# A change to a kernel

A Trainium2 kernel in raw Bass. Each change is traced through the code before it is run; then its result is given, and at the end why.

## The reference

~~~python
import numpy as np
import jax
import jax.numpy as jnp
def _softmax(x, axis=-1):
    return jax.nn.softmax(x, axis=axis)
def _gelu(x):
    return jax.nn.gelu(x, approximate=True)
def _silu(x):
    return jax.nn.silu(x)
def _sigmoid(x):
    return jax.nn.sigmoid(x)
def _layernorm(x, axis=-1, eps=1e-05):
    m = jnp.mean(x, axis=axis, keepdims=True)
    v = jnp.var(x, axis=axis, keepdims=True)
    return (x - m) / jnp.sqrt(v + eps)
def _scatter_add(tgt, idx, src, axis=0):
    return tgt.at[idx].add(src)
def _segment_sum(src, seg, n):
    return jax.ops.segment_sum(src, seg, n)
kernel_name = 'mk_xattn_ffn_d1_seqx_r8_0f091e'
def setup_inputs(seed: int=0):
    np.random.seed(seed)
    _w = jnp.asarray
    def _rec_inputs():
        import jax
        import jax.numpy as jnp
        _rk = jax.random.key(seed)
        x = 0.0002417 + 0.9998 * jax.random.normal(jax.random.fold_in(_rk, 1), (2, 512, 128), jnp.float32)
        _lenS = 512 - jax.random.randint(jax.random.fold_in(_rk, 7), (2,), 0, max(1, 512 // 4) + 1, jnp.int32)
        _lenS2 = 77 - jax.random.randint(jax.random.fold_in(_rk, 8), (2,), 0, max(1, 77 // 4) + 1, jnp.int32)
        _ctx_1024P = jax.random.normal(jax.random.fold_in(_rk, 11), (2, 16, 128), jnp.float32)
        _ctx_1024c = jax.random.dirichlet(jax.random.fold_in(_rk, 511), 0.3 * jnp.ones((16,), jnp.float32), (2, 77))
        _ctx_1024t = jnp.einsum('bsk,bkd->bsd', _ctx_1024c, _ctx_1024P)
        _ctx_1024t = _ctx_1024t * jax.lax.rsqrt(jnp.mean(jnp.square(_ctx_1024t)) + 1e-12) * 0.953939
        ctx_1024 = 7.22013e-05 + 1.00017 * (_ctx_1024t + 0.3 * jax.random.normal(jax.random.fold_in(_rk, 611), (2, 77, 128), jnp.float32))
        _validS = jnp.arange(512)[None, :] < _lenS[:, None]
        _validS2 = jnp.arange(77)[None, :] < _lenS2[:, None]
        _causal = jnp.tril(jnp.ones((512, 512), dtype=bool))
        mask_Bx1xSxS2_ik1 = jnp.where(jnp.broadcast_to(_validS2[:, None, None, :], (2, 1, 512, 77)), 1, 0).astype(jnp.int32)
        return (x, ctx_1024, mask_Bx1xSxS2_ik1)
    x, ctx_1024, mask_Bx1xSxS2_ik1 = _rec_inputs()
    def _L0_xattn_setup():
        import jax, jax.numpy as jnp
        import numpy as np
        EMBED = 128
        HEADS = 16
        HEAD_DIM = EMBED // HEADS
        B, S = (4, 256)
        key = jax.random.key(seed)
        ks = jax.random.split(key, 9)
        inp = {'values': jax.random.normal(ks[0], (B, S, EMBED), jnp.float32), 'keys': jax.random.normal(ks[1], (B, S, EMBED), jnp.float32), 'queries': jax.random.normal(ks[2], (B, S, EMBED), jnp.float32), 'mask': jax.random.randint(ks[3], (B, 1, S, S), 0, 2, jnp.int32), 'Wv': jax.random.normal(ks[4], (HEAD_DIM, HEAD_DIM), jnp.float32) / np.sqrt(HEAD_DIM), 'Wk': jax.random.normal(ks[5], (HEAD_DIM, HEAD_DIM), jnp.float32) / np.sqrt(HEAD_DIM), 'Wq': jax.random.normal(ks[6], (HEAD_DIM, HEAD_DIM), jnp.float32) / np.sqrt(HEAD_DIM), 'Wo': jax.random.normal(ks[7], (EMBED, EMBED), jnp.float32) / np.sqrt(EMBED), 'bo': jax.random.normal(ks[8], (EMBED,), jnp.float32) * 0.01}
        return inp
    _L0_xattn_all = _L0_xattn_setup()
    _L0_xattn_in = {k: v for k, v in _L0_xattn_all.items() if k in ('Wv', 'Wk', 'Wq', 'Wo', 'bo')}
    del _L0_xattn_all
    def _L0_ffn_setup():
        import jax, jax.numpy as jnp
        import numpy as np
        TOP_K = 2
        def _mlp(x, w_fc, w_proj):
            return jnp.square(jax.nn.relu(x @ w_fc.T)) @ w_proj.T
        key = jax.random.key(seed)
        ks = jax.random.split(key, 6)
        B, S, D, E = (4, 256, 128, 8)
        d_ff = 4 * D
        x = jax.random.normal(ks[0], (B, S, D), dtype=jnp.float32)
        router_w = jax.random.normal(ks[1], (E, D), dtype=jnp.float32) * 0.02
        w_fc = jax.random.normal(ks[2], (E, d_ff, D), dtype=jnp.float32) * 0.02
        w_proj = jax.random.normal(ks[3], (E, D, d_ff), dtype=jnp.float32) * 0.02
        shared_fc = jax.random.normal(ks[4], (d_ff, D), dtype=jnp.float32) * 0.02
        shared_proj = jax.random.normal(ks[5], (D, d_ff), dtype=jnp.float32) * 0.02
        return {'x': x, 'router_w': router_w, 'w_fc': w_fc, 'w_proj': w_proj, 'shared_fc': shared_fc, 'shared_proj': shared_proj}
    _L0_ffn_all = _L0_ffn_setup()
    _L0_ffn_in = {k: v for k, v in _L0_ffn_all.items() if k in ('router_w', 'w_fc', 'w_proj', 'shared_fc', 'shared_proj')}
    del _L0_ffn_all
    return {'x': x, 'ctx_1024': ctx_1024, 'mask_Bx1xSxS2_ik1': mask_Bx1xSxS2_ik1, 'L0_xattn_Wv': _L0_xattn_in['Wv'], 'L0_xattn_Wk': _L0_xattn_in['Wk'], 'L0_xattn_Wq': _L0_xattn_in['Wq'], 'L0_xattn_Wo': _L0_xattn_in['Wo'], 'L0_xattn_bo': _L0_xattn_in['bo'], 'L0_ffn_router_w': _L0_ffn_in['router_w'], 'L0_ffn_w_fc': _L0_ffn_in['w_fc'], 'L0_ffn_w_proj': _L0_ffn_in['w_proj'], 'L0_ffn_shared_fc': _L0_ffn_in['shared_fc'], 'L0_ffn_shared_proj': _L0_ffn_in['shared_proj']}
def reference(x, ctx_1024, mask_Bx1xSxS2_ik1, L0_xattn_Wv, L0_xattn_Wk, L0_xattn_Wq, L0_xattn_Wo, L0_xattn_bo, L0_ffn_router_w, L0_ffn_w_fc, L0_ffn_w_proj, L0_ffn_shared_fc, L0_ffn_shared_proj):
    import jax
    import jax.numpy as jnp
    def _L0_xattn_ref(values, keys, queries, mask, Wv, Wk, Wq, Wo, bo):
        import jax, jax.numpy as jnp
        import numpy as np
        EMBED = 128
        HEADS = 16
        HEAD_DIM = EMBED // HEADS
        B, S = (4, 256)
        N, q_len = (queries.shape[0], queries.shape[1])
        v_len, k_len = (values.shape[1], keys.shape[1])
        v = values.reshape(N, v_len, HEADS, HEAD_DIM)
        k = keys.reshape(N, k_len, HEADS, HEAD_DIM)
        q = queries.reshape(N, q_len, HEADS, HEAD_DIM)
        v = jnp.einsum('nlhd,ed->nlhe', v, Wv)
        k = jnp.einsum('nlhd,ed->nlhe', k, Wk)
        q = jnp.einsum('nlhd,ed->nlhe', q, Wq)
        energy = jnp.einsum('nqhd,nkhd->nhqk', q, k)
        energy = jnp.where(mask == 0, jnp.float32(-1e+20), energy)
        attention = jax.nn.softmax(energy / np.sqrt(EMBED).astype(np.float32), axis=3)
        out = jnp.einsum('nhql,nlhd->nqhd', attention, v).reshape(N, q_len, EMBED)
        return out @ Wo.T + bo
    def _L0_ffn_ref(x, router_w, w_fc, w_proj, shared_fc, shared_proj):
        import jax, jax.numpy as jnp
        import numpy as np
        TOP_K = 2
        def _mlp(x, w_fc, w_proj):
            return jnp.square(jax.nn.relu(x @ w_fc.T)) @ w_proj.T
        B, S, D = x.shape
        E = router_w.shape[0]
        T = B * S
        flat = x.reshape(T, D)
        logits = flat @ router_w.T
        probs = jax.nn.softmax(logits.astype(jnp.float32), axis=-1)
        topk_p, topk_i = jax.lax.top_k(probs, TOP_K)
        topk_w = (topk_p / jnp.maximum(topk_p.sum(-1, keepdims=True), 1e-09)).astype(flat.dtype)
        combine = jnp.zeros((T, E), dtype=flat.dtype)
        combine = combine.at[jnp.arange(T)[:, None], topk_i].add(topk_w)
        out = jnp.zeros_like(flat)
        for e in range(E):
            out = out + _mlp(flat, w_fc[e], w_proj[e]) * combine[:, e:e + 1]
        out = out + _mlp(flat, shared_fc, shared_proj)
        return out.reshape(B, S, D)
    x = x + _L0_xattn_ref(ctx_1024, ctx_1024, _layernorm(x, axis=-1), mask_Bx1xSxS2_ik1, L0_xattn_Wv, L0_xattn_Wk, L0_xattn_Wq, L0_xattn_Wo, L0_xattn_bo)
    x = x + _L0_ffn_ref(_layernorm(x, axis=-1), L0_ffn_router_w, L0_ffn_w_fc, L0_ffn_w_proj, L0_ffn_shared_fc, L0_ffn_shared_proj)
    return x
_drawn_inputs = setup_inputs
def setup_inputs(seed=0):
    import zlib
    import numpy as np
    out = dict(_drawn_inputs(seed))
    spreads = {}
    factors = {'L0_xattn_bo': 5.91,
     'L0_ffn_router_w': 3.577,
     'L0_ffn_w_fc': 3.433,
     'L0_ffn_w_proj': 3.087,
     'L0_ffn_shared_fc': 2.922}
    for name, (base, spread) in spreads.items():
        noise = np.random.default_rng([zlib.crc32(name.encode()), seed]).standard_normal(out[name].shape)
        drawn = base * np.exp(spread * noise) if base else spread * noise
        out[name] = jnp.asarray(drawn.astype(out[name].dtype))
    for name, factor in factors.items():
        out[name] = (out[name] * factor).astype(out[name].dtype)
    return out
~~~

## The kernel

This version passes the check below. Parts that the changes do not touch are left out, as marked.

~~~python
from contextlib import ExitStack
import concourse.bass as bass
from concourse import mybir
F32 = mybir.dt.float32
F32R = mybir.dt.float32r
BF16 = mybir.dt.bfloat16
I32 = mybir.dt.int32
U32 = mybir.dt.uint32
ALU = mybir.AluOpType
ACT = mybir.ActivationFunctionType
AX_X = mybir.AxisListType.X
P = 128
B, S, D = 2, 512, 128
NT = B * S // P
TB = S // P
H, HD = 16, 8
SK = 77
SKP = 80
UH = H // 2
JH = 4
NU = NT * 2
UPB = TB * 2
CH = UH * SKP // P
NE = 8
NN = NE + 1
FF = 512
FT = FF // P
TOPK = 2
TLAG = 3
PNR = 4
WARM = 9
EPS = 1e-5
# ... lines 33 to 52 stand in the diff
        def sb(name, shape, dt):
            return ctx.enter_context(nc.sbuf_tensor(name, shape, dt))
        def sem(name):
            return ctx.enter_context(nc.semaphore(name))
        slots_dram = nc.dram_tensor("slots_dram", (NTILE * P, ROW), F32).ap()
        y_dram = nc.dram_tensor("y_dram", (TOPK * B * S, D), F32).ap()
        x_area = sb("x_area", [P, 3 * NT * D], F32)
# ... lines 60 to 66 stand in the diff
        wo_sb = sb("wo_sb", [P, D + NE], F32)
        bo_sb = sb("bo_sb", [P, D], F32)
        ident = sb("ident", [P, P], F32)
# ... lines 70 to 82 left out
        k_t = sb("k_t", [P, B * SK], F32)
        v_t = sb("v_t", [P, B, SK], F32)
        vblk_t = sb("vblk_t", [P, B, H, SKP], F32)
# ... lines 86 to 92 stand in the diff
        s_sum = sb("s_sum", [P, 2, UH], F32)
        s_rec = sb("s_rec", [P, 2, UH], F32)
        p_area = sb("p_area", [P, 4 * UH * SK + 2 * CH * S], F32)
# ... lines 96 to 103 stand in the diff
        rows = sb("rows", [P, NT, TOPK, ROW], F32)
        empty = sb("empty", [P, ROW], F32)
        ints = sb("ints", [P, 64], I32)
        iota_e = sb("iota_e", [P, NE], F32)
# ... lines 108 to 114 stand in the diff
        top = sb("top", [P, B, TB, NE], F32)
        top_at = sb("top_at", [P, B, TB, NE], U32)
        gap = sb("gap", [P, B, TB], F32)
        gap_exp = sb("gap_exp", [P, B, TB], F32)
        w_den = sb("w_den", [P, B, TB], F32)
        sel = sb("sel", [P, B, TOPK, TB, NE], BF16)
        sel_sum = sb("sel_sum", [P, B, NE], BF16)
# ... lines 122 to 148 stand in the diff
        PROB_BANK = (4, 5)
        PV_BANK, MISC_BANK = 6, 7
        X_BANK = (6, 7, 4, 5)
# ... lines 152 to 157 stand in the diff
        w_in = [sem(f"w_in{n}") for n in range(NN)]
# ... lines 159 to 165 stand in the diff
            "ident_ready", "const_ready", "bd_ready", "head_ready"))
        bias_ready, xbo_ready, vblk_t_ready = sem("bias_ready"), sem("xbo_ready"), sem("vblk_t_ready")
        var_ready, rstd_ready, xn_ready = sem("var_ready"), sem("rstd_ready"), sem("xn_ready")
        xt_done, xn_hi_done, xn_lo_done = sem("xt_done"), sem("xn_hi_done"), sem("xn_lo_done")
        kv_done, kv_read, kq_done, kq_split, warm_ready = (sem(n) for n in (
            "kv_done", "kv_read", "kq_done", "kq_split", "warm_ready"))
        kblk_ready = [[sem(f"kblk_ready{b}{half}") for half in range(2)] for b in range(B)]
        vt_done, vblk_ready = sem("vt_done"), sem("vblk_ready")
        score_done, max_done, sub_done, exp_done, sum_done, rec_done, norm_done = (sem(n) for n in (
            "score_done", "max_done", "sub_done", "exp_done", "sum_done", "rec_done", "norm_done"))
        pt_done, pt_read, pv_half, attn_read, proj_o = (sem(n) for n in (
            "pt_done", "pt_read", "pv_half", "attn_read", "proj_o"))
        x2_done, xt2_done, xn2_read = sem("x2_done"), sem("xt2_done"), sem("xn2_read")
        empty_ready, table_ready = sem("empty_ready"), sem("table_ready")
        logit_done, gap_done, gap_exp_done, sel_done, sel_sum_done = (sem(n) for n in (
            "logit_done", "gap_done", "gap_exp_done", "sel_done", "sel_sum_done"))
        rank_done, weight_done, copy_done, slot_done, net_done = (sem(n) for n in (
            "rank_done", "weight_done", "copy_done", "slot_done", "net_done"))
        up_done, relu_done, square_done, down_done = (sem(n) for n in (
            "up_done", "relu_done", "square_done", "down_done"))
        base_done, y_read, xgt_done, xgt_read, total_done = (sem(n) for n in (
            "base_done", "y_read", "xgt_done", "xgt_read", "total_done"))
        def at_least(eng, s, n):
            if n > 0:
                eng.wait_ge(s, n)
        def heads_of(bank):
            return ps[:, bank, 0:JH * SK].rearrange("p (j k) -> p j k", k=SK)
        def key_blocks(eng, dst, src, b, half):
            heads = slice(half * UH, half * UH + UH)
            eng.wait_ge(kq_split, 2)
            eng.tensor_tensor(dst[:, b, heads, :],
                              src[:, b, :].bitcast(F32).unsqueeze(1).broadcast_to([P, UH, SK]),
# ... lines 198 to 215 stand in the diff
        block = ctx.enter_context(nc.Block())
        @block.sync
        def _(sp):
            x_v = x.rearrange("(t p) d -> p t d", p=P)
            sp.dma_start(x_sb[:, 0:TB, :], x_v[:, 0:TB, :]).then_inc(x_in[0], 16)
            sp.dma_start(ctx_sb[:, :], ctx_t).then_inc(ctx_in, 16)
# ... lines 222 to 225 left out
            sp.dma_start(x_sb[:, TB:NT, :], x_v[:, TB:NT, :]).then_inc(x_in[1], 16)
            sp.dma_start(wo_sb[:, :], wo_r).then_inc(wo_in, 16)
            sp.dma_start(bo_sb[:, :], bo.partition_broadcast(P)).then_inc(bo_in, 16)
            sp.wait_ge(empty_ready, 1)
            sp.dma_start(slots_dram.rearrange("(i p) c -> p i c", p=P),
                         empty[:, :].unsqueeze(1).broadcast_to([P, NTILE, ROW])).then_inc(slots_set, 16)
# ... lines 232 to 249 stand in the diff
            sp.wait_ge(total_done, 1)
            sp.dma_start(out_v[:, 0:TB, :], x2[:, 0:TB, :]).then_inc(out_done, 16)
            sp.wait_ge(out_done, 16 * 2)
        @block.gpsimd
        def _(pool):
            steps = [0]
            def link(ins):
                steps[0] += 1
                ins.then_inc(pool_step, 1)
                pool.wait_ge(pool_step, steps[0])
            link(pool.memset(head_mask[:, :], 1.0))
            link(pool.affine_select(out=head_mask[:, :], in_=head_mask[:, :], compare_op=ALU.is_ge, fill=0.0,
                                    base=0, pattern=[[-HD, H]], channel_multiplier=1))
            pool.affine_select(out=head_mask[:, :], in_=head_mask[:, :], compare_op=ALU.is_ge, fill=0.0,
                               base=HD - 1, pattern=[[HD, H]], channel_multiplier=-1).then_inc(head_ready, 1)
            link(pool.memset(ident[:, :], 0.0))
            pool.affine_select(out=ident[:, :], in_=ident[:, :], compare_op=ALU.not_equal, fill=1.0,
                               base=0, pattern=[[-1, P]], channel_multiplier=1).then_inc(ident_ready, 1)
# ... lines 268 to 289 left out
            def normalise(k):
                pool.wait_ge(rec_done, k + 1)
                at_least(pool, pt_done, 2 * (k - PNR + 1))
                pool.tensor_tensor(prob_n[:, k % PNR, :, 0:SK], prob[:, k % 2, :, :],
                                   s_rec[:, k % 2, :].unsqueeze(2).broadcast_to([P, UH, SK]),
                                   ALU.mult).then_inc(norm_done, 1)
            def add_bias(b):
                pool.wait_ge(bo_in, 16)
                pool.wait_ge(x_in[b], 16)
                tiles = slice(b * TB, (b + 1) * TB)
# ... lines 300 to 302 left out
            def v_blocks(b):
                pool.wait_ge(kv_read, 2)
                pool.tensor_tensor(vblk_t[:, b, :, 0:SK], v_t[:, b, :].unsqueeze(1).broadcast_to([P, H, SK]),
                                   head_mask[:, :].unsqueeze(2).broadcast_to([P, H, SK]),
                                   ALU.mult).then_inc(vblk_t_ready, 1)
            def tables():
                pool.iota(ints[:, 0:16], pattern=[[1024, TOPK], [P, NT]], base=0, channel_multiplier=1)
# ... lines 310 to 330 stand in the diff
                                        base=-1, pattern=[[1, P]], channel_multiplier=-1))
                pool.tensor_copy(upper[:, :], upper_f).then_inc(table_ready, 1)
            v_blocks(0)
# ... lines 334 to 349 left out
            def send_rows(b, first, last):
                pool.wait_ge(slots_set, 16)
                pool.wait_ge(weight_done, b + 1)
                pool.wait_ge(copy_done, b + 1)
                pool.wait_ge(slot_done, b + 1)
                for i in range(first, last):
# ... lines 356 to 362 stand in the diff
            send_rows(1, 0, TOPK * TB)
            for i in range(NTILE):
# ... lines 365 to 372 stand in the diff
                          bass.AP(tensor=small.tensor, offset=0, ap=[[0, H], [SMALL, HD], [1, SMALL]]))\
                .then_inc(small_in, 16)
            act.wait_ge(kv_done, 1)
            act.activation(k_t[:, :], ps[:, PROB_BANK[0], 0:B * SK], ACT.Copy).then_inc(kv_read, 1)
            act.activation(v_t[:, :, :].rearrange("p b k -> p (b k)"),
                           ps[:, PROB_BANK[0], 256:256 + B * SK], ACT.Copy).then_inc(kv_read, 1)
            act.wait_ge(kq_done, 1)
            act.activation(kq_hi[:, :, :], ps[:, PROB_BANK[1], 0:B * SK].rearrange("p (b k) -> p b k", k=SK),
                           ACT.Copy).then_inc(kq_split, 1)
# ... lines 382 to 385 left out
            def spread_keys(dst, src, b, half):
                act.wait_ge(kq_split, 2)
                for head in range(half * UH, half * UH + UH):
                    last = act.activation(dst[:, b, head, :], src[:, b, :].bitcast(F32), ACT.Copy,
# ... lines 390 to 424 left out
            for k in range(NU + TLAG):
# ... lines 426 to 441 left out
                if k == 5:
                    act.wait_ge(xt_done, NT)
                    act.activation(xn_hi[:, 1, :], ps[:, PV_BANK, :], ACT.Copy).then_inc(xn_hi_done, 1)
# ... lines 445 to 449 left out
            def relu(u):
                act.wait_ge(up_done, u + 1)
                at_least(act, square_done, u - RSLOTS + 1)
                act.activation(r[:, u % RSLOTS, :], ps[:, UP_BANK[u % UPBANKS], :], ACT.Relu).then_inc(relu_done, 1)
# ... lines 454 to 484 stand in the diff
        @block.vector
        def _(dve):
            steps = [0]
            def step(ins):
                steps[0] += 1
                ins.then_inc(dve_step, 1)
            def link(ins):
                step(ins)
                dve.wait_ge(dve_step, steps[0])
            def layer_norm_stats(which, src, g):
                for t in range(g * TB, (g + 1) * TB):
                    last = dve.bn_stats(stats[:, which, t, :], src[:, t, :])
                link(last)
                for t in range(g * TB, (g + 1) * TB):
                    last = dve.bn_aggr(mv[:, which, t, :], stats[:, which, t, :])
                link(last)
                dve.tensor_scalar(var_eps[:, which, g * TB:(g + 1) * TB], mv[:, which, g * TB:(g + 1) * TB, 1],
                                  EPS, None, ALU.add).then_inc(var_ready, 1)
# ... lines 503 to 555 left out
            def route(b):
                dve.wait_ge(logit_done, b + 1)
                logits = ps[:, MISC_BANK, 0:TB * NE].rearrange("p (t e) -> p t e", e=NE)
                for t in range(TB):
                    last = dve.max(top[:, b, t, :], logits[:, t, :])
                link(last)
                for t in range(TB):
                    last = dve.max_index(top_at[:, b, t, :], top[:, b, t, :], logits[:, t, :])
# ... lines 564 to 570 left out
                dve.tensor_tensor(gap[:, b, :], top[:, b, :, 1], top[:, b, :, 0], ALU.subtract).then_inc(gap_done, 1)
                dve.wait_ge(sel_done, b + 1)
                with nc.allow_low_precision("counts of at most eight"):
# ... lines 574 to 580 stand in the diff
                link(dve.tensor_scalar(w_den[:, b, :], gap_exp[:, b, :], 1.0, None, ALU.add))
                link(dve.reciprocal(rows[:, tiles, 0, WT], w_den[:, b, :]))
                dve.tensor_tensor(rows[:, tiles, 1, WT], gap_exp[:, b, :], rows[:, tiles, 0, WT], ALU.mult)\
                    .then_inc(weight_done, 1)
            def over_tiles(a):
                return a.unsqueeze(1).broadcast_to([P, TB, NE])
            def assign(b):
                dve.wait_ge(rank_done, b + 1)
# ... lines 589 to 638 stand in the diff
                    layer_norm_stats(0, x_sb, 1)
                if k < NU:
# ... lines 641 to 649 left out
                if k == 6:
                    dve.wait_ge(xn_hi_done, TB + 1)
                    dve.tensor_tensor(xn_lo[:, 1, :], ps[:, PV_BANK, :], xn_hi[:, 1, :].bitcast(F32),
                                      ALU.subtract).then_inc(xn_lo_done, 1)
                if k == 14:
                    residual(0)
                    layer_norm_stats(1, x2, 0)
                if k == 15:
                    layer_norm_apply(2, 1, x2, xn2, 0)
# ... lines 659 to 678 stand in the diff
            for u in range(1, FT):
# ... lines 680 to 691 stand in the diff
                link(dve.tensor_tensor(x2[:, tiles, :], x2[:, tiles, :], y_in[:, 0, tiles, :], ALU.add))
                dve.tensor_tensor(x2[:, tiles, :], x2[:, tiles, :], y_in[:, 1, tiles, :], ALU.add)\
                    .then_inc(total_done, 1)
        @block.tensor
        def _(pe):
# ... lines 697 to 701 left out
            def keep_warm(count):
                for _ in range(count):
                    pe.matmul(ps[:, 3, :], lhsT=warm[:, 0:P], rhs=warm[:, :], start=True, stop=True)
# ... lines 705 to 766 left out
            def pv(b, c):
# ... lines 768 to 773 left out
                ins = pe.matmul(ps[:, PV_BANK, :], lhsT=vblk[:, b * 2 * CH + c, :],
# ... lines 775 to 777 left out
            def project_out(b):
# ... lines 779 to 784 left out
                for t in range(TB):
                    last = pe.matmul(ps[:, MISC_BANK, t * P:(t + 1) * P], lhsT=attn_t[:, t * P:(t + 1) * P],
                                     rhs=wo_sb[:, 0:D], start=True, stop=True)
                last.then_inc(proj_o, 1)
            xn2 = rows[:, :, 0, 0:D]
            def logits(b):
                pe.wait_ge(xn2_read, b + 1)
                for t in range(TB):
                    last = pe.matmul(ps[:, MISC_BANK, t * NE:(t + 1) * NE],
                                     lhsT=xn2_t[:, b, t * P:(t + 1) * P],
                                     rhs=wo_sb[:, D:D + NE], start=True, stop=True)
                last.then_inc(logit_done, 1)
            def ranks(b):
                pe.wait_ge(sel_done, b + 1)
                first = True
                for k in range(TOPK):
                    pe.matmul(rank_ps(), lhsT=upper[:, :], rhs=sel[:, b, k, :, :], start=first, stop=False)
                    first = False
# ... lines 803 to 816 stand in the diff
            for k in range(NU + TLAG):
                if k < NU:
# ... lines 819 to 823 left out
                if 4 <= k < 9:
# ... lines 825 to 833 left out
                    for j in range(4):
                        c = 4 * c0 + j
                        last = pe.transpose(ps[:, MISC_BANK, j * P:(j + 1) * P], flat[:, c * P:(c + 1) * P],
                                            ident[:, :])
                    last.then_inc(vt_done, 1)
# ... lines 839 to 848 left out
                    transpose_x(2, xn2, 0, MISC_BANK, xt2_done)
                if k == 16:
# ... lines 851 to 860 stand in the diff
                    at_least(pe, relu_done, u - UPBANKS + 1)
                    pe.matmul(ps[:, UP_BANK[u % UPBANKS], :], lhsT=w[:, 0, f * P:(f + 1) * P], rhs=xn2_t[:, b, :],
# ... lines 863 to 875 stand in the diff
            def transpose_group(g):
                pe.wait_ge(xg_in[g], 16)
                at_least(pe, xgt_read, g - 1)
                if g == 0:
                    pe.wait_ge(pt_read, 2 * NU)
                if g == 1:
                    pe.wait_ge(attn_read, B)
                for i in tiles_of(g):
                    last = pe.transpose(ps[:, XT_BANK[g % 2], i % GROUP * P:(i % GROUP + 1) * P], xg[:, i, 0:D],
# ... lines 885 to 909 stand in the diff
                    last = pe.matmul(ps[:, Y_BANK[i % 2], 0:D], lhsT=hid[:, u % HSLOTS, f * P:(f + 1) * P],
                                     rhs=wt[:, FF + f * P:FF + (f + 1) * P], start=(f == 0), stop=(f == FT - 1))
                last.then_inc(down_done, 1)
# ... lines 913 to 917 left out
            transpose_x(3, xn2, 1, MISC_BANK, xt2_done)
            logits(1)
# ... lines 920 to 938 stand in the diff
    import concourse.bacc as bacc
    from concourse.bass_utils import run_bass_kernel_spmd
# ... lines 941 to 962 left out
~~~

## The check

Each version is built for the chip and then run in the instruction-level simulator with its race detector on. The run must end, and the outputs must be finite and agree with the reference within bounds. A version can fail by a data race, a semaphore race, a deadlock, NaN or inf, wrong values, a read of memory that it has not written, or a refusal by the build. The simulator fills memory that was never written with NaN and refuses most reads of bytes that still belong to an earlier tile.

## Change 1, to the kernel above

~~~diff
--- before.py
+++ after.py
@@ -33,20 +33,21 @@
 MASKED = -1e20
 SCALE = 1.0 / float(D) ** 0.5
 SMALL = 3 * HD
-NDYN = (TOPK * B * S) // P - 1
-NTILE = NE + NDYN
+NDYN = (TOPK * S) // P - 1
+TPH = NE + NDYN
+NTILE = B * TPH
 ROW = D + 4
 ID, WT = D, D + 1
 SKIP = 4095
-NSPARE = NDYN - NE
 GROUP = 4
-NG = -(-NTILE // GROUP)
-NSH = B * FT
+GPH = -(-TPH // GROUP)
+NG = B * GPH
 HSLOTS = 8
 RSLOTS = 4
+YSLOTS = 3 * NT
+XSLOTS = 20
 UPBANKS = 3
 SENT_FIRST = 5
-WARM_TILES = 28
 def xattn_moe(nc, x, ctx_t, mask, small, wo_r, bo, w_all, out):
     ctx = ExitStack()
     with ctx:
@@ -60,7 +61,7 @@
         x_sb = x_area[:, 0:NT * D].rearrange("p (t d) -> p t d", d=D)
         xn = x_area[:, NT * D:2 * NT * D].rearrange("p (t d) -> p t d", d=D)
         x_bo = x_area[:, 2 * NT * D:3 * NT * D].rearrange("p (t d) -> p t d", d=D)
-        y_sb = x_area[:, 0:NTILE * D].rearrange("p (i d) -> p i d", d=D)
+        y_sb = x_area[:, :].rearrange("p (i d) -> p i d", d=D)
         ctx_sb = sb("ctx_sb", [P, B * SK], F32)
         mask_sb = sb("mask_sb", [P, NT, SK], I32)
         small_sb = sb("small_sb", [P, SMALL], F32)
@@ -86,7 +87,7 @@
         kq_hi = sb("kq_hi", [P, B, SK], F32R)
         kq_lo = sb("kq_lo", [P, B, SK], F32R)
         mask_bias = sb("mask_bias", [P, NT, SK], BF16)
-        v_area = sb("v_area", [P, NTILE * P], F32)
+        v_area = sb("v_area", [P, XSLOTS * P], F32)
         vblk = v_area[:, 0:B * 2 * CH * P].rearrange("p (c q) -> p c q", q=P)
         xg_t = v_area[:, :].rearrange("p (i q) -> p i q", q=P)
         s_max = sb("s_max", [P, 2, UH], F32)
@@ -96,8 +97,10 @@
         s_sub = p_area[:, 0:2 * UH * SK].rearrange("p (i h k) -> p i h k", i=2, h=UH)
         prob = p_area[:, 2 * UH * SK:4 * UH * SK].rearrange("p (i h k) -> p i h k", i=2, h=UH)
         prob_t = p_area[:, 4 * UH * SK:].rearrange("p (i c q) -> p i c q", i=2, c=CH)
-        w_spare = p_area[:, 0:NSPARE * 2 * FF].rearrange("p (i c) -> p i c", c=2 * FF)
-        prob_n = sb("prob_n", [P, PNR, UH, SKP], F32)
+        w_spare = p_area[:, 0:NDYN * 2 * FF].rearrange("p (i c) -> p i c", c=2 * FF)
+        n_area = sb("n_area", [P, PNR * UH * SKP], F32)
+        prob_n = n_area[:, :].rearrange("p (i h k) -> p i h k", i=PNR, h=UH)
+        r = n_area[:, 0:RSLOTS * S].rearrange("p (i s) -> p i s", i=RSLOTS)
         attn_t = sb("attn_t", [P, S], F32)
         x2 = sb("x2", [P, NT, D], F32)
         xn2_t = sb("xn2_t", [P, B, S], F32)
@@ -108,7 +111,6 @@
         thresholds = sb("thresholds", [P, NE - 1], F32)
         k_extra = sb("k_extra", [P, NE], F32)
         iota_tile = sb("iota_tile", [P, NDYN], F32)
-        end_weight = sb("end_weight", [P, 2 * NE], F32)
         before = sb("before", [P, NE, NE], F32)
         upper = sb("upper", [P, P], BF16)
         ones = sb("ones", [P, P], BF16)
@@ -122,27 +124,21 @@
         first_slot = sb("first_slot", [P, B, TOPK, TB], F32)
         over = sb("over", [P, NE, NE - 1], F32)
         extra = sb("extra", [P, B, NE], F32)
-        extra_new = sb("extra_new", [P, NE], F32)
         below = sb("below", [P, NE, NE], F32)
         base_tile = sb("base_tile", [P, B, NE], F32)
         shift0 = sb("shift0", [P, NE], F32)
-        shift1 = sb("shift1", [P, NE], F32)
-        limit1 = sb("limit1", [P, NE], F32)
-        extra_all = sb("extra_all", [P, 1], F32)
         moved = sb("moved", [P, TB, NE], F32)
-        moved1 = sb("moved1", [P, TB, NE], F32)
         slot_e = sb("slot_e", [P, TB, NE], F32)
         slot_sel = sb("slot_sel", [P, TOPK, TB, NE], F32)
         slot_f = sb("slot_f", [P, TOPK, TB], F32)
         slot = sb("slot", [P, B, TOPK, TB], U32)
-        tile_end = sb("tile_end", [1, 2 * NE], F32)
-        tile_cmp = sb("tile_cmp", [1, NDYN, 2 * NE], F32)
-        tile_net = sb("tile_net", [1, 16], I32)
+        tile_end = sb("tile_end", [1, NE], F32)
+        tile_cmp = sb("tile_cmp", [1, NDYN, NE - 1], F32)
+        tile_net = sb("tile_net", [1, B, 8], I32)
         w = sb("w", [P, NN, 2 * FF], F32)
         g_area = sb("g_area", [P, NTILE * ROW], F32)
         xg = g_area[:, :].rearrange("p (i c) -> p i c", c=ROW)
         y_in = g_area[:, 0:TOPK * NT * D].rearrange("p (k t d) -> p k t d", k=TOPK, d=D)
-        r = sb("r", [P, RSLOTS, S], F32)
         hid = sb("hid", [P, HSLOTS, S], F32)
         upper_f = hid[:, 0, 0:P]
         ps = ctx.enter_context(nc.psum_tensor("ps", [P, 8, 512], F32))
@@ -152,6 +148,7 @@
         UP_BANK = (0, 1, 2)
         Y_BANK = (3, 4)
         XT_BANK = (5, 6)
+        SHARED_BANK = (3, 5)
         x_in = [sem("x_in0"), sem("x_in1")]
         mask_in = [sem("mask_in0"), sem("mask_in1")]
         ctx_in, small_in, wo_in, bo_in = (sem(n) for n in ("ctx_in", "small_in", "wo_in", "bo_in"))
@@ -159,7 +156,9 @@
         extra_in = [sem(f"extra_in{j}") for j in range(NDYN)]
         xg_in = [sem(f"xg_in{g}") for g in range(NG)]
         y_in_done = [sem("y_in0"), sem("y_in1")]
-        slots_set, slots_done, y_out = sem("slots_set"), sem("slots_done"), sem("y_out")
+        slots_set = sem("slots_set")
+        y_out = [sem("y_out0"), sem("y_out1")]
+        slots_done = [sem("slots_done0"), sem("slots_done1")]
         out_done = sem("out_done")
         pool_step, dve_step = sem("pool_step"), sem("dve_step")
         ident_ready, const_ready, bd_ready, head_ready = (sem(n) for n in (
@@ -198,18 +197,28 @@
                               head_mask[:, heads].unsqueeze(2).broadcast_to([P, UH, SK]), ALU.mult)\
                .then_inc(kblk_ready[b][half], 1)
         def weights_of(i):
-            if i < NE:
-                return w[:, 1 + i, :]
-            j = i - NE
-            return w_spare[:, j, :] if j < NSPARE else w[:, 1 + j - NSPARE, :]
+            j = i % TPH
+            return w[:, 1 + j, :] if j < NE else w_spare[:, j - NE, :]
         def tiles_of(g):
-            return range(g * GROUP, min(NTILE, (g + 1) * GROUP))
+            b, q = g // GPH, g % GPH
+            return range(b * TPH + q * GROUP, b * TPH + min(TPH, (q + 1) * GROUP))
+        def group_of(i):
+            j = i % TPH
+            return i // TPH * GPH + j // GROUP, j % GROUP == 1
+        def block_of(i):
+            return FT + i
+        LAST_BLOCKS = FT + NTILE
+        def downs(u):
+            if u < FT:
+                return 1
+            return u - FT + 2 if u < LAST_BLOCKS else NTILE + 2
         def rank_ps():
             return ps[:, MISC_BANK, 64:64 + TB * NE].rearrange("p (t e) -> p t e", e=NE)
         def count_ps():
             return ps[:, MISC_BANK, 128:128 + NE]
         def load_y(eng, y_v, k):
-            eng.wait_ge(y_out, 16 * NTILE)
+            eng.wait_ge(y_out[0], 16 * TPH)
+            eng.wait_ge(y_out[1], 16 * TPH)
             for h in range(2):
                 tiles = slice(h * TB, (h + 1) * TB)
                 eng.dma_start(y_in[:, k, tiles, :], y_v[:, k, tiles, :]).then_inc(y_in_done[h], 16)
@@ -232,18 +241,20 @@
             for n in range(NN):
                 sp.dma_start(w[:, n, :], w_all[n, :, :]).then_inc(w_in[n], 16)
             slots_v = slots_dram.rearrange("(i p) c -> p i c", p=P)
-            sp.wait_ge(slots_done, 16 * TOPK * NT)
-            for g in range(NG):
-                i = tiles_of(g)
-                sp.dma_start(xg[:, i[0]:i[-1] + 1, :], slots_v[:, i[0]:i[-1] + 1, :]).then_inc(xg_in[g], 16)
-            sp.wait_ge(net_done, 1)
-            sp.wait_ge(attn_read, B)
-            for j in range(NDYN):
-                if j >= NSPARE:
-                    sp.wait_ge(down_done, B + j - NSPARE + 1)
-                n = sp.value_load(tile_net[0:1, j:j + 1], min_val=0, max_val=NE - 1)
-                sp.dma_start(weights_of(NE + j), w_all[bass.ds(n + 1, 1), :, :].rearrange("n p c -> p (n c)"))\
-                  .then_inc(extra_in[j], 16)
+            for b in range(B):
+                sp.wait_ge(slots_done[b], 16 * TOPK * TB)
+                for g in range(b * GPH, (b + 1) * GPH):
+                    i = tiles_of(g)
+                    sp.dma_start(xg[:, i[0]:i[-1] + 1, :], slots_v[:, i[0]:i[-1] + 1, :]).then_inc(xg_in[g], 16)
+                sp.wait_ge(net_done, b + 1)
+                sp.wait_ge(attn_read, B)
+                for j in range(NDYN):
+                    i = b * TPH + NE + j
+                    if b > 0:
+                        sp.wait_ge(down_done, downs(block_of(i - TPH)))
+                    n = sp.value_load(tile_net[0:1, b, j:j + 1], min_val=0, max_val=NE - 1)
+                    sp.dma_start(weights_of(i), w_all[bass.ds(n + 1, 1), :, :].rearrange("n p c -> p (n c)"))\
+                      .then_inc(extra_in[j], 16)
             y_v = y_dram.rearrange("(k t p) d -> p k t d", k=TOPK, p=P)
             out_v = out.rearrange("(t p) d -> p t d", p=P)
             load_y(sp, y_v, 0)
@@ -310,21 +321,18 @@
                 pool.iota(ints[:, 16:24], pattern=[[1, NE]], base=0, channel_multiplier=0)
                 pool.iota(ints[:, 24:31], pattern=[[P, NE - 1]], base=P, channel_multiplier=0)
                 pool.iota(ints[:, 32:40], pattern=[[-P, NE]], base=(NE - 1) * P, channel_multiplier=0)
-                link(pool.iota(ints[:, 40:55], pattern=[[1, NDYN]], base=0, channel_multiplier=0))
+                link(pool.iota(ints[:, 40:40 + NDYN], pattern=[[1, NDYN]], base=0, channel_multiplier=0))
                 for k in range(TOPK):
                     pool.tensor_copy(rows[:, :, k, ID:ID + 1].rearrange("p t c -> p (t c)").bitcast(I32),
                                      ints[:, NT * k:NT * (k + 1)])
                 pool.tensor_copy(iota_e[:, :], ints[:, 16:24])
                 pool.tensor_copy(thresholds[:, :], ints[:, 24:31])
                 pool.tensor_copy(k_extra[:, :], ints[:, 32:40])
-                pool.tensor_copy(iota_tile[:, :], ints[:, 40:55])
+                pool.tensor_copy(iota_tile[:, :], ints[:, 40:40 + NDYN])
                 pool.memset(ones[:, :], 1.0)
                 pool.memset(rows[:, :, :, WT + 1:ROW], 0.0)
                 pool.memset(upper_f, 1.0)
-                pool.memset(end_weight[:, :], 1.0)
                 link(pool.memset(before[:, :, :], 1.0))
-                pool.memset(end_weight[:, NE - 1:NE], float(1 - NE))
-                pool.memset(end_weight[:, 2 * NE - 1:2 * NE], float(1 - NE))
                 pool.affine_select(out=before[:, :, :], in_=before[:, :, :], compare_op=ALU.is_ge, fill=0.0,
                                    base=-1, pattern=[[1, NE], [-1, NE]], channel_multiplier=0)
                 link(pool.affine_select(out=upper_f, in_=upper_f, compare_op=ALU.is_ge, fill=0.0,
@@ -356,7 +364,7 @@
                     k, t = i // TB, i % TB
                     pool.indirect_dma_start(
                         out=slots_dram, out_offset=bass.IndirectOffsetOnAxis(ap=slot[:, b, k, t:t + 1], axis=0),
-                        in_=rows[:, b * TB + t, k, :], in_offset=None).then_inc(slots_done, 16)
+                        in_=rows[:, b * TB + t, k, :], in_offset=None).then_inc(slots_done[b], 16)
             send_rows(0, 0, SENT_FIRST)
             root_inverse(3, 1, 1)
             send_rows(0, SENT_FIRST, TOPK * TB)
@@ -365,8 +373,8 @@
                 pool.wait_ge(y_read, i + 1)
                 pool.indirect_dma_start(
                     out=y_dram, out_offset=bass.IndirectOffsetOnAxis(ap=xg[:, i, ID:ID + 1].bitcast(U32), axis=0),
-                    in_=y_sb[:, i, :], in_offset=None, bounds_check=TOPK * B * S - 1, oob_is_err=False)\
-                    .then_inc(y_out, 16)
+                    in_=y_sb[:, i % YSLOTS, :], in_offset=None, bounds_check=TOPK * B * S - 1, oob_is_err=False)\
+                    .then_inc(y_out[i // TPH], 16)
         @block.scalar
         def _(act):
             act.dma_start(small_sb[:, :],
@@ -454,31 +462,33 @@
             def read_group(g):
                 i = tiles_of(g)
                 act.wait_ge(xgt_done, g + 1)
-                act.activation(xg_t[:, i[0]:i[-1] + 1, :],
+                at = i[0] % TPH
+                act.activation(xg_t[:, at:at + len(i), :],
                                ps[:, XT_BANK[g % 2], 0:len(i) * P].rearrange("p (i q) -> p i q", q=P),
                                ACT.Copy).then_inc(xgt_read, 1)
             def weigh(i):
-                act.wait_ge(down_done, B + i + 1)
-                act.activation(y_sb[:, i, :], ps[:, Y_BANK[i % 2], 0:D], ACT.Copy,
+                act.wait_ge(down_done, downs(block_of(i)))
+                if i == YSLOTS:
+                    act.wait_ge(y_out[0], 16 * TPH)
+                act.activation(y_sb[:, i % YSLOTS, :], ps[:, Y_BANK[i % 2], 0:D], ACT.Copy,
                                scale=xg[:, i, WT:WT + 1]).then_inc(y_read, 1)
             for u in range(FT):
                 relu(u)
             read_xn2(1)
             copy_rows(1)
             gap_exps(1)
-            for u in range(FT, NSH):
-                relu(u)
-                act.wait_ge(relu_done, u + 1)
-                act.activation(hid[:, u, :], r[:, u % RSLOTS, :], ACT.Square).then_inc(square_done, 1)
             read_group(0)
             for i in range(NTILE):
-                relu(NSH + i)
-                if i % GROUP == 1 and i // GROUP + 1 < NG:
-                    read_group(i // GROUP + 1)
+                relu(block_of(i))
+                g, second = group_of(i)
+                if second and g + 1 < NG:
+                    read_group(g + 1)
                 if i >= 2:
                     weigh(i - 2)
             weigh(NTILE - 2)
             weigh(NTILE - 1)
+            for u in range(LAST_BLOCKS, LAST_BLOCKS + FT):
+                relu(u)
             load_y(act, y_dram.rearrange("(k t p) d -> p k t d", k=TOPK, p=P), 1)
             act.wait_ge(total_done, 2)
             act.dma_start(out.rearrange("(t p) d -> p t d", p=P)[:, TB:NT, :], x2[:, TB:NT, :]).then_inc(out_done, 16)
@@ -574,7 +584,7 @@
                     dve.tensor_reduce(sel_sum[:, b, :], sel[:, b, :, :, :].rearrange("p k t e -> p e k t"),
                                       mybir.AxisListType.XY, ALU.add).then_inc(sel_sum_done, 1)
                 step(dve.tensor_scalar(first_slot[:, b, :, :], top_at[:, b, :, 0:TOPK].rearrange("p t k -> p k t"),
-                                       float(P), None, ALU.mult))
+                                       float(P), float(b * TPH * P), ALU.mult, ALU.add))
             def weigh(b):
                 tiles = slice(b * TB, (b + 1) * TB)
                 dve.wait_ge(gap_exp_done, b + 1)
@@ -589,50 +599,26 @@
                 link(dve.tensor_tensor(over[:, :, :], count_ps().unsqueeze(2).broadcast_to([P, NE, NE - 1]),
                                        thresholds[:, :].unsqueeze(1).broadcast_to([P, NE, NE - 1]), ALU.is_gt))
                 link(dve.tensor_reduce(extra[:, b, :], over[:, :, :], AX_X, ALU.add))
-                new = extra[:, 0, :]
-                if b > 0:
-                    new = extra_new[:, :]
-                    link(dve.tensor_tensor(new, extra[:, 1, :], extra[:, 0, :], ALU.subtract))
                 link(dve.tensor_tensor(below[:, :, :], before[:, :, :],
-                                       new.unsqueeze(1).broadcast_to([P, NE, NE]), ALU.mult))
+                                       extra[:, b, :].unsqueeze(1).broadcast_to([P, NE, NE]), ALU.mult))
                 link(dve.tensor_reduce(base_tile[:, b, :], below[:, :, :], AX_X, ALU.add))
-                if b == 0:
-                    link(dve.scalar_tensor_tensor(shift0[:, :], base_tile[:, 0, :], float(P), k_extra[:, :],
-                                                  ALU.mult, ALU.add))
-                else:
-                    link(dve.scalar_tensor_tensor(shift1[:, :], base_tile[:, 1, :], float(P), shift1[:, :],
-                                                  ALU.mult, ALU.add))
+                link(dve.scalar_tensor_tensor(shift0[:, :], base_tile[:, b, :], float(P), k_extra[:, :],
+                                              ALU.mult, ALU.add))
                 link(dve.scalar_tensor_tensor(moved[:, :, :], rank_ps(), float(P), over_tiles(shift0[:, :]),
                                               ALU.is_ge, ALU.mult))
-                if b > 0:
-                    link(dve.tensor_tensor(moved1[:, :, :], rank_ps(), over_tiles(limit1[:, :]), ALU.is_ge))
-                    link(dve.tensor_tensor(moved1[:, :, :], moved1[:, :, :], over_tiles(shift1[:, :]), ALU.mult))
-                    link(dve.tensor_tensor(moved[:, :, :], moved[:, :, :], moved1[:, :, :], ALU.add))
                 link(dve.tensor_tensor(slot_e[:, :, :], moved[:, :, :], rank_ps(), ALU.add))
                 link(dve.tensor_tensor(slot_sel[:, :, :, :], sel[:, b, :, :, :],
                                        slot_e[:, :, :].unsqueeze(1).broadcast_to([P, TOPK, TB, NE]), ALU.mult))
                 link(dve.tensor_reduce(slot_f[:, :, :], slot_sel[:, :, :, :], AX_X, ALU.add))
                 dve.tensor_tensor(slot[:, b, :, :], slot_f[:, :, :], first_slot[:, b, :, :], ALU.add)\
                     .then_inc(slot_done, 1)
-            def carry():
-                link(dve.tensor_reduce(extra_all[:, :], extra[:, 0, :], AX_X, ALU.add))
-                link(dve.tensor_tensor(shift1[:, :], k_extra[:, :], shift0[:, :], ALU.subtract))
-                link(dve.scalar_tensor_tensor(shift1[:, :], extra_all[:, :].broadcast_to([P, NE]), float(P),
-                                              shift1[:, :], ALU.mult, ALU.add))
-                link(dve.scalar_tensor_tensor(shift1[:, :], extra[:, 0, :], float(-P), shift1[:, :],
-                                              ALU.mult, ALU.add))
-                link(dve.tensor_scalar(limit1[:, :], extra[:, 0, :], float(P), float(P), ALU.mult, ALU.add))
-                link(dve.tensor_tensor(tile_end[:, 0:NE], base_tile[0:1, 0, :], extra[0:1, 0, :], ALU.add))
-            def nets():
-                link(dve.tensor_tensor(tile_end[:, NE:], base_tile[0:1, 1, :], extra_new[0:1, :], ALU.add))
-                link(dve.tensor_scalar(tile_end[:, NE:], tile_end[:, NE:], extra_all[0:1, :], None, ALU.add))
+            def nets(b):
+                link(dve.tensor_tensor(tile_end[:, :], base_tile[0:1, b, :], extra[0:1, b, :], ALU.add))
                 link(dve.tensor_tensor(tile_cmp[:, :, :],
-                                       tile_end[:, :].unsqueeze(1).broadcast_to([1, NDYN, 2 * NE]),
-                                       iota_tile[0:1, :].unsqueeze(2).broadcast_to([1, NDYN, 2 * NE]), ALU.is_le))
-                link(dve.tensor_tensor(tile_cmp[:, :, :], tile_cmp[:, :, :],
-                                       end_weight[0:1, :].unsqueeze(1).broadcast_to([1, NDYN, 2 * NE]), ALU.mult))
+                                       tile_end[:, 0:NE - 1].unsqueeze(1).broadcast_to([1, NDYN, NE - 1]),
+                                       iota_tile[0:1, :].unsqueeze(2).broadcast_to([1, NDYN, NE - 1]), ALU.is_le))
                 with nc.allow_low_precision("whole numbers below eight"):
-                    dve.tensor_reduce(tile_net[:, 0:NDYN], tile_cmp[:, :, :], AX_X, ALU.add).then_inc(net_done, 1)
+                    dve.tensor_reduce(tile_net[:, b, 0:NDYN], tile_cmp[:, :, :], AX_X, ALU.add).then_inc(net_done, 1)
             for k in range(NU + 1):
                 if k == 0:
                     dve.wait_ge(x_in[1], 16)
@@ -659,20 +645,19 @@
             route(0)
             weigh(0)
             assign(0)
-            carry()
+            nets(0)
             residual(1)
             layer_norm_stats(1, x2, 1)
             def square(u):
                 dve.wait_ge(relu_done, u + 1)
                 if u >= HSLOTS:
-                    before_u = u - HSLOTS
-                    dve.wait_ge(down_done, before_u // FT + 1 if before_u < NSH else B + before_u - NSH + 1)
+                    dve.wait_ge(down_done, downs(u - HSLOTS))
                 dve.tensor_tensor(hid[:, u % HSLOTS, :], r[:, u % RSLOTS, :], r[:, u % RSLOTS, :], ALU.mult)\
                     .then_inc(square_done, 1)
             def add_shared(b):
                 tiles = slice(b * TB, (b + 1) * TB)
-                dve.wait_ge(down_done, b + 1)
-                dve.tensor_tensor(x2[:, tiles, :], ps[:, Y_BANK[b], :].rearrange("p (t d) -> p t d", d=D),
+                dve.wait_ge(down_done, 1 if b == 0 else NTILE + 2)
+                dve.tensor_tensor(x2[:, tiles, :], ps[:, SHARED_BANK[b], :].rearrange("p (t d) -> p t d", d=D),
                                   x2[:, tiles, :], ALU.add).then_inc(base_done, 1)
             square(0)
             layer_norm_apply(3, 1, x2, xn2, 1)
@@ -680,12 +665,12 @@
                 square(u)
             route(1)
             weigh(1)
+            add_shared(0)
             assign(1)
-            nets()
-            add_shared(0)
+            nets(1)
+            for u in range(FT, LAST_BLOCKS + FT):
+                square(u)
             add_shared(1)
-            for i in range(NTILE):
-                square(NSH + i)
             for h in range(2):
                 tiles = slice(h * TB, (h + 1) * TB)
                 dve.wait_ge(y_in_done[h], 16 * TOPK)
@@ -803,14 +788,9 @@
                     for t in range(TB - 1):
                         pe.matmul(rank_ps()[:, t + 1:TB, :], lhsT=ones[:, :],
                                   rhs=sel[:, b, k, t, :].unsqueeze(1).broadcast_to([P, TB - 1 - t, NE]),
-                                  start=False, stop=b == 0 and k == TOPK - 1 and t == TB - 2)
-                if b > 0:
-                    pe.wait_ge(sel_sum_done, b)
-                    pe.matmul(rank_ps(), lhsT=ones[:, :],
-                              rhs=sel_sum[:, 0, :].unsqueeze(1).broadcast_to([P, TB, NE]), start=False, stop=True)
+                                  start=False, stop=k == TOPK - 1 and t == TB - 2)
                 pe.wait_ge(sel_sum_done, b + 1)
-                for a in range(b + 1):
-                    last = pe.matmul(count_ps(), lhsT=ones[:, :], rhs=sel_sum[:, a, :], start=(a == 0), stop=(a == b))
+                last = pe.matmul(count_ps(), lhsT=ones[:, :], rhs=sel_sum[:, b, :], start=True, stop=True)
                 last.then_inc(rank_done, 1)
             pv_at = {7: (0, (0, 1)), 8: (0, (2, 3)), 9: (0, (4,)), 11: (0, (5, 6, 7)), 12: (0, (8, 9)),
                      15: (1, (0,)), 16: (1, (1, 2)), 17: (1, (3, 4))}
@@ -851,10 +831,12 @@
                     logits(0)
                 if k == 17:
                     ranks(0)
+            def first_shared(b):
+                return 0 if b == 0 else LAST_BLOCKS
             def up_shared(b):
                 pe.wait_ge(xn2_read, b + 1)
                 for f in range(FT):
-                    u = FT * b + f
+                    u = first_shared(b) + f
                     if u == 0:
                         pe.wait_ge(sub_done, NU)
                         pe.wait_ge(w_in[0], 16)
@@ -863,13 +845,13 @@
                               start=True, stop=True).then_inc(up_done, 1)
             def down_shared(b, first, last):
                 if first == 0:
-                    pe.wait_ge(square_done, FT * (b + 1))
+                    pe.wait_ge(square_done, first_shared(b) + FT)
                     if b == 1:
-                        pe.wait_ge(pt_read, 2 * NU)
+                        pe.wait_ge(xgt_read, NG)
                 for t in range(first, last):
                     for f in range(FT):
-                        ins = pe.matmul(ps[:, Y_BANK[b], t * P:(t + 1) * P],
-                                        lhsT=hid[:, FT * b + f, t * P:(t + 1) * P],
+                        ins = pe.matmul(ps[:, SHARED_BANK[b], t * P:(t + 1) * P],
+                                        lhsT=hid[:, (first_shared(b) + f) % HSLOTS, t * P:(t + 1) * P],
                                         rhs=w[:, 0, FF + f * P:FF + (f + 1) * P], start=(f == 0), stop=(f == FT - 1))
                 if last == TB:
                     ins.then_inc(down_done, 1)
@@ -885,25 +867,26 @@
                                         ident[:, :])
                 last.then_inc(xgt_done, 1)
             def up(i):
-                u = NSH + i
-                if i % GROUP == 0:
-                    pe.wait_ge(xgt_read, i // GROUP + 1)
+                u = block_of(i)
+                j = i % TPH
+                if j % GROUP == 0:
+                    pe.wait_ge(xgt_read, group_of(i)[0] + 1)
                 pe.wait_ge(relu_done, u - UPBANKS + 1)
-                if i < NE:
-                    pe.wait_ge(w_in[1 + i], 16)
+                if j < NE:
+                    pe.wait_ge(w_in[1 + j], 16)
                 else:
-                    pe.wait_ge(extra_in[i - NE], 16)
+                    pe.wait_ge(extra_in[j - NE], 16 * (i // TPH + 1))
                 wt = weights_of(i)
                 for f in range(FT):
                     last = pe.matmul(ps[:, UP_BANK[u % UPBANKS], f * P:(f + 1) * P], lhsT=wt[:, f * P:(f + 1) * P],
-                                     rhs=xg_t[:, i, :], start=True, stop=True)
+                                     rhs=xg_t[:, j, :], start=True, stop=True)
                 last.then_inc(up_done, 1)
             def down(i):
-                u = NSH + i
+                u = block_of(i)
                 pe.wait_ge(square_done, u + 1)
-                if i < B:
-                    pe.wait_ge(base_done, i + 1)
-                else:
+                if i == 0:
+                    pe.wait_ge(base_done, 1)
+                elif i > 1:
                     pe.wait_ge(y_read, i - 1)
                 wt = weights_of(i)
                 for f in range(FT):
@@ -920,19 +903,18 @@
             down_shared(0, 0, 3)
             ranks(1)
             down_shared(0, 3, TB)
-            up_shared(1)
-            down_shared(1, 0, TB)
-            pe.wait_ge(base_done, 1)
-            keep_warm(WARM_TILES)
             transpose_group(0)
             for i in range(NTILE):
                 up(i)
-                if i % GROUP == 1 and i // GROUP + 1 < NG:
-                    transpose_group(i // GROUP + 1)
+                g, second = group_of(i)
+                if second and g + 1 < NG:
+                    transpose_group(g + 1)
                 if i >= 2:
                     down(i - 2)
             down(NTILE - 2)
             down(NTILE - 1)
+            up_shared(1)
+            down_shared(1, 0, TB)
 def kernel(x, ctx_1024, mask_Bx1xSxS2_ik1, L0_xattn_Wv, L0_xattn_Wk, L0_xattn_Wq, L0_xattn_Wo, L0_xattn_bo,
            L0_ffn_router_w, L0_ffn_w_fc, L0_ffn_w_proj, L0_ffn_shared_fc, L0_ffn_shared_proj):
     import numpy as np
~~~

### Trace

1. The hunks in order.
 - Constants: NDYN = 1024//128 - 1 = 7, TPH = 15, NTILE = 30, GPH = 4, NG = 8, YSLOTS = 24, XSLOTS = 20. NSPARE, NSH and WARM_TILES go.
 - `y_sb` is viewed over all of `x_area`.
 - `v_area`/`xg_t` shrink from 23 to 20 slots.
 - `w_spare` uses NDYN. `n_area` holds both `prob_n` and `r`.
 - Routing scratch is removed; `tile_end`, `tile_cmp` and `tile_net` are reshaped; `g_area` grows to 30 tiles.
 - SHARED_BANK = (3, 5). `y_out` and `slots_done` become pairs.
 - Helpers are rewritten: `weights_of`, `tiles_of`, `group_of`, `block_of`, `downs`.
 - sync: row and weight loads run per half. gpsimd: iota widths, scatter semaphores, `i % YSLOTS`.
 - scalar: `read_group` slot, `weigh` reuse wait, all squares leave this engine.
 - vector: `assign`, `nets(b)`, squares of 38 blocks, order of `add_shared`.
 - tensor: ranks per half, shared block 1 last, `up`/`down` indices, warm-up removed.

2. Space. `g_area` gains 7*132*4 = 3696 bytes. `v_area` loses 3*128*4 = 1536 and the separate `r` loses 4*512*4 = 8192, so the total falls. `n_area` holds 4*8*80 = 2560 floats and `r` needs 2048. `vblk` needs 2*2*5 = 20 slots of P, which is XSLOTS. `w_spare` needs 7*1024 = 7168 of 4*8*77 + 2*5*512 = 7584 floats. All fit.

3. Can `relu(0)` write `r` while `prob_n` is still read? It follows `act.wait_ge(up_done, u + 1)`. `up_shared` is defined after the tensor loop over `range(NU + TLAG)`, so its calls follow that loop. The loop's own lines for the `prob_n` transposes are left out, but TLAG belongs to it. The Trainium skill's TensorE page says matmuls complete in program order, so an `up_done` increment comes after earlier transposes. On the printed lines this closes.

4. Slot placement. `first_slot` adds b*15*128 = 0 or 1920, and an expert adds 128 each. A half has 1024 entries, so the extra tiles number at most 7 = NDYN. `nets(b)` counts seven tile ends `is_le` j, giving an expert from 0 to 7, inside the `value_load` limits. `shift0` is rewritten for half 1 only after the linked steps of half 0. `tile_net[:, b, 0:NDYN]` has separate rows per half, read after `net_done` b+1. The per-half rank and count matmuls need no carry. These close.

5. Semaphores of the loads. `slots_done[b]` reaches 16*8 = 128, the value waited for. `extra_in[j]` gets 16 and later 32. The second load waits `downs(block_of(8 + j))`, which is block 12 + j, hence 10 + j. `down_done` is 1 after shared 0 and i + 2 after tile i, so 10 + j means tile 8 + j is finished; its `extra_in` wait of 16 has passed and its weights are read. No semaphore race.

6. Deadlock by order? sync issues row groups 4 to 7 before any second-half weight wait. `transpose_group(4)` follows `up(13)` on the tensor queue and needs `slots_done[1]`, which needs `assign(1)`. That needs `ranks(1)` and `add_shared(0)`, both ahead of every expert block. `down(i)` needs `square(block_of(i))`, and `square(u)` needs `downs(u - 8)`: u = 8 needs 1, u = 12 needs 2 (tile 0), u = 34 needs 24 (tile 22), u = 37 needs 27 (tile 25). Every one is earlier in the tensor order. The final count is 1 + 30 + 1 = 32, which is `NTILE + 2`. `weigh(24)` waits for 240 on `y_out[0]`, which needs only `y_read` 15. No cycle.

7. PSUM banks. `down(0)` reuses bank 3 after `base_done` 1. `down(1)` takes bank 4, whose readers ended at `pt_read` 2*NU in `transpose_group(0)`. Later downs wait `y_read` i - 1. `down_shared(1)` takes bank 5 after `xgt_read` 8, so `read_group(6)` is done. Closed.

8. Reuse of `y_sb` and `xg_t`. Slot 0 is rewritten by `weigh(24)` after the wait on all fifteen first-half scatters; tiles 24 to 29 take slots 0 to 5. `read_group(4)` rewrites `xg_t` slots 0 to 3 after `xgt_done` 5, whose transposes follow `up(13)`, so `up(0)` to `up(3)` are done. `read_group(7)` rewrites slots 12 to 14 after `transpose_group(7)`, issued after `up(24)`. `y_in` over `xg` waits for both `y_out` totals. Closed as ordering.

9. Do the columns written by `transpose_group` match those read by `read_group`? The writer is unchanged: `ps[:, XT_BANK[g % 2], i % GROUP * P:(i % GROUP + 1) * P]`, for `i in tiles_of(g)`. The reader takes `0:len(i) * P` in order and puts it at `at = i[0] % TPH`.
 - g = 0: tiles 0 to 3 go to columns 0, 1, 2, 3. Correct.
 - g = 3: tiles 12 to 14 go to columns 0, 1, 2. Correct.
 - g = 4: `tiles_of` gives range(15, 19), and 15 % 4 = 3. Tiles 15, 16, 17, 18 go to columns 3, 0, 1, 2.
 - `read_group(4)` then fills slots 0, 1, 2, 3 with tiles 16, 17, 18, 15.

10. Does a later index undo the rotation? `up(15)` uses `rhs=xg_t[:, j, :]` with j = 15 % 15 = 0, so it multiplies tile 16's tokens by `weights_of(15)`, expert 0. `weigh(15)` scales by `xg[:, 15, WT]`, and the scatter takes its rows from `xg[:, 15, ID]`. So tile 15's tokens receive a result computed from tile 16's tokens. Nothing restores the order, which is rotated because TPH = 15 is not a multiple of GROUP = 4.

11. Last group: tiles 27, 28, 29 go to columns 3, 0, 1 of bank 6. The reader takes columns 0 to 2, so slot 12 holds tile 28, slot 13 holds tile 29, and slot 14 holds column 2. Column 2 was last written by group 5, where tile 22 (22 % 4 = 2) landed. Those bytes were written and are finite, so this is neither a NaN nor an unwritten read. The access is ordered by `xgt_done` and stays inside the bank.

12. Size of the error. Each of the fifteen second-half tiles has wrong activations, so the tokens of the second sequence get other tokens' expert outputs. With `w_fc` near 0.07 and normalised inputs, the hidden values are of order 0.8 before the square, and the projection gives contributions of order 1. That is far from rounding. Rows of empty slots are dropped through the SKIP identifier (4095 against the bound 2047) and do not affect it.

13. Weighing. The examined waits and bank uses closed, and the one certain fault is the rotated column index in the second half, met on every schedule. It raises no race and no NaN. The forecast is that the run ends with finite but wrong values in the second sequence.

Verdict before the run: it gives wrong values (chance of passing: 3 in 100).

### Result

The version gave wrong values.

~~~text
output 0 (2, 512, 128): relative error 4.480e-01 (under 2e-2 is asked for); farthest at (1, 262, 26): -1.5531315803527832 for 2.7150561809539795
~~~

## Trying a fix

Step 9 found this fault: `transpose_group` still places tile i at `i % GROUP`, while `read_group` takes columns in order from 0. The farthest element, (1, 262, 26), lies in the second sequence, whose tiles 15 to 29 are rotated. The writer needs the column counted from `i % TPH`.

~~~diff
--- before.py
+++ after.py
@@ -864,5 +864,6 @@
                     pe.wait_ge(attn_read, B)
                 for i in tiles_of(g):
-                    last = pe.transpose(ps[:, XT_BANK[g % 2], i % GROUP * P:(i % GROUP + 1) * P], xg[:, i, 0:D],
+                    at = i % TPH % GROUP
+                    last = pe.transpose(ps[:, XT_BANK[g % 2], at * P:(at + 1) * P], xg[:, i, 0:D],
                                         ident[:, :])
                 last.then_inc(xgt_done, 1)
~~~

Each half now starts at column 0: tiles 15 to 18 take columns 0 to 3, and tiles 27 to 29 take columns 0 to 2, as `read_group` expects. The first half is unchanged, since its tile numbers are below `TPH`. No wait, count or allocation changes. The remaining risk is a second numerical slip in the second half's routing that the rotation hid; the slot and network arithmetic closes on recount. Chance of passing: 93 in 100.

The patched version passed the check.

The pass confirms that counting the column from the start of the half clears the wrong values. The patch cures the fault: the transposes now write the columns that `read_group` copies. It gives up no overlap and no part of the change, and adds no wait. `up` and `group_of` already count with `i % TPH`, so no other printed place needs it. The patched version was not run on a chip.

## Why change 1 failed

Writer and reader of a group must use the same column for the same tile. The rule comes from the code alone.

In the passing kernel `tiles_of` started every group at `g * GROUP`, so `i % GROUP` counted from 0 and agreed with the reader. The change starts the second half at `b * TPH`, which is not a multiple of GROUP. A chip would compute the same wrong sums, since this is index arithmetic and not timing.

The trace in hindsight. The forecast before the first run was right. Step 9 decided it by setting `i % GROUP` against `at = i[0] % TPH` at g = 4. Step 10 holds that no later index restores the order, and step 11 holds on slot 14 and tile 22's leftover column.

Step 3 rested partly on left-out lines, those of the `prob_n` transposes. The patched version passed with every other changed line kept, so the simulator raised nothing in that run against steps 2 to 8 on space, waits, banks and slot reuse. Whether a chip would agree on those was not run.

To carry over. When a tile sequence is cut into parts whose length is not a multiple of the group size, check that the writer and the reader of a group still give each tile the same place. Counting both from the part's start is one way to do so.
